# A change to a kernel

A Trainium2 kernel in Tile for eight cores. Each change is traced through the code before it is run; then its result is given, and at the end why.

## The inputs

From the reference program:

~~~python
kernel_name = 'mk_conv_attn_hybrid_d2_conv_nchw512_r4_6087c5'
~~~

The reference program's inputs, by name, type and shape, before any split over the cores:

~~~text
x: bfloat16 [32, 128, 32, 32]
L0_conv_gn_w: bfloat16 [128]
L0_conv_gn_b: bfloat16 [128]
L0_conv_qkv_w: bfloat16 [384, 128]
L0_conv_qkv_b: bfloat16 [384]
L0_conv_proj_w: bfloat16 [128, 128]
L0_conv_proj_b: bfloat16 [128]
L1_attn_in_proj_w: bfloat16 [384, 128]
L1_attn_in_proj_b: bfloat16 [384]
L1_attn_out_w: bfloat16 [128, 128]
L1_attn_out_b: bfloat16 [128]
L1_attn_ln1_g: bfloat16 [128]
L1_attn_ln1_b: bfloat16 [128]
L1_attn_w1: bfloat16 [512, 128]
L1_attn_b1: bfloat16 [512]
L1_attn_w2: bfloat16 [128, 512]
L1_attn_b2: bfloat16 [128]
L1_attn_ln2_g: bfloat16 [128]
L1_attn_ln2_b: bfloat16 [128]
L1_ffn_kernel: bfloat16 [128, 128]
L1_ffn_bias: bfloat16 [128]
L1_ffn_input_scale: bfloat16 [1]
L1_ffn_kernel_scale: bfloat16 [1]
L1_ffn_output_grad_scale: bfloat16 [1]
~~~

## The kernel

This version passes the check below.

~~~python
import numpy as np
import ml_dtypes
from concourse import mybir
import concourse.bass as bass
from concourse.kernels.custom_comms.mesh import tile_mesh_allgather_device
from concourse.libnrt import ArmIdentity, get_dma_mask_from_physical
F32 = mybir.dt.float32
BF = mybir.dt.bfloat16
U16 = mybir.dt.uint16
I32 = mybir.dt.int32
A = mybir.AluOpType
AF = mybir.ActivationFunctionType
ET = mybir.EngineType
AX = mybir.AxisListType
NB = 4
CH = 512
def input_shard_spec():
    return {"x": (("core_a", "core_b", "hbm"), None, None, None)}
GAP = 2
LIVE = 8
PACE = 3
HEAD = 18
LAM = 1.0
HOLD = 1200
ALT = 100
HALVED = set()
PIECES3 = [(NB - 1, 0, 512), (NB - 1, 512, 1024)]
WARM = (8, 2, 2, 0)
RC_MAX = 1e25
RC_MIN = 1e-25
def _const_arrays():
    bf = ml_dtypes.bfloat16
    ident = np.eye(128, dtype=np.float32)
    cen = ident - 1.0 / 128
    sel = np.zeros((128, 2, 32), np.float32)
    for s in range(2):
        sel[:, s, 16 * s:16 * s + 16] = 1.0 / 128
    sc = np.zeros((128, 8), np.float32)
    for g in range(8):
        sc[16 * g, g] = 1.0
    cb = np.concatenate([ident, cen, sel.reshape(128, 64), sc], axis=1).astype(bf)
    grp = np.kron(np.eye(32), np.full((4, 4), 0.25)).astype(np.float32)
    c = np.arange(128)
    me = (((c >> 4) & 1) == 0).astype(np.float32)
    cf = np.concatenate([grp, me[:, None], 1 - me[:, None]], axis=1).astype(np.float32)
    return cb, cf
class Model:
    def __init__(self):
        self.e = {"pe": 0.0, "act": 0.0, "dve": 0.0, "pool": 0.0}
        self.t = 0.0
        self.out = 0.0
        self.slots = {"G": [0.0] * 8}
        self.used = []
        self.pool = True
    def begin(self, t):
        self.t = self.out = t
        self.used = []
    def slot(self, kind):
        q = self.slots[kind]
        f = q.pop(0)
        f = f if f < 1e11 else self.e["pe"] + 900
        q.append(1e12)
        self.e["pe"] = max(self.e["pe"], f)
        self.used.append((kind, q, len(q) - 1))
    def pe(self, cost):
        self.e["pe"] = max(self.e["pe"], self.t) + cost
    def op(self, eng, cost, after="pe"):
        t0 = max(self.t, self.e["pe"] + 170) if after == "pe" else self.out
        self.e[eng] = max(self.e[eng], t0) + cost
        self.out = max(self.out, self.e[eng] + 60)
    def fin(self, eng, cost):
        return max(self.e[eng], max(self.t, self.e["pe"] + 170)) + cost
    def end(self):
        self.out = max(self.out, self.e["pe"])
        for k, q in self.slots.items():
            for i, v in enumerate(q):
                if v == 1e12:
                    q[i] = self.out
        return self.out
def kernel(tc, ins, outs):
    nc = tc.nc
    out = outs[0]
    PS = bass.MemoryType.PSUM
    arms = {ArmIdentity(k, n=128).logical: ArmIdentity(k, n=128) for k in range(128)}
    cb_np, cf_np = _const_arrays()
    cb_d = nc.inline_tensor(cb_np, name="cst_bf")
    cf_d = nc.inline_tensor(cf_np, name="cst_f")
    M = Model()
    from contextlib import ExitStack
    with ExitStack() as es:
        P = lambda name, bufs, **k: es.enter_context(tc.tile_pool(name=name, bufs=bufs, **k))
        wp = P("wp", 1)
        bigp = P("big", 3)
        sl = P("sl", 1)
        class Sel:
            def __init__(self, pool):
                self.pool = pool
            def tile(self, shape, dt, tag, name, **k):
                if not safe[0]:
                    return self.pool.tile(shape, dt, tag=tag, name=name, **k)
                tag = {"zsq1": "zsq", "zsq2": "zsq", "zsq3": "zsq", "zsq4": "zsq", "z2": "z", "z3": "z", "z4": "z",
                       "aT": "zsq", "y": "q", "qE512": "zsq", "Pn": "hh", "sd": "hh", "y2": "On", "t2": "u", "yq": "k", "qw512": "xh"}.get(tag, tag)
                return sl.tile(shape, dt, tag="s" + tag, name="s" + name)
        safe = [False]
        big = Sel(bigp)
        wk = Sel(P("wk", 2))
        sm = Sel(P("sm", 4))
        psG = P("psG", 8, space=PS)
        V, S, T, GP = nc.vector, nc.scalar, nc.tensor, nc.gpsimd
        def G(shape=(128, 512), dt=F32):
            M.slot("G")
            return psG.tile(list(shape), dt, tag="G", name="g")
        def mm(o, l, r, start=True, stop=True):
            n = 1
            for d in r.shape[1:]:
                n *= d
            M.pe(max(25, n * 0.515))
            T.matmul(o, l, r, start=start, stop=stop)
        def tr(o, i):
            M.pe(66)
            T.transpose(o, i, ident)
        def evac(o, p, bias=None, relu=False):
            n = 1
            for d in o.shape[1:]:
                n *= d
            ca, cd = 50 + .83 * n + (94 if bias is not None else 0), 64 + 1.04 * n + (60 if bias is not None else 0)
            if M.fin("act", ca) <= M.fin("dve", cd):
                M.op("act", ca)
                if bias is None:
                    S.copy(o, p)
                else:
                    S.activation(o, p, AF.Relu if relu else AF.Identity, bias=bias)
            else:
                M.op("dve", cd)
                if bias is None:
                    V.tensor_copy(o, p)
                elif relu:
                    V.tensor_scalar(o, p, bias, 0.0, A.add, A.max)
                else:
                    V.tensor_scalar(o, p, bias, None, A.add)
        def tt(o, a, b, op):
            w = o.shape[-1] / 512
            fp = max(M.e["pool"], M.out) + 50 + 1060 * w
            fd = max(M.e["dve"], M.out) + (1 + LAM) * (60 + 300 * w)
            if fp < fd and M.pool and not safe[0]:
                M.op("pool", 50 + 1060 * w, "out")
                GP.tensor_tensor(o, a, b, op)
            else:
                M.op("dve", 60 + 300 * w, "out")
                V.tensor_tensor(o, a, b, op)
        def evac_sq(z, zsq, p, bias):
            w = z.shape[-1] / 512
            cd, ca, cs, cp = 120 + 540 * w, 144 + 427 * w, 60 + 300 * w, 50 + 1060 * w
            d0, a0 = M.fin("dve", cd), M.fin("act", ca)
            z0 = min(a0, d0) + 60
            zc = ca if a0 <= d0 else cd
            both = max(a0, d0) + LAM * (ca + cd)
            sdve = max(M.e["dve"] if a0 <= d0 else d0, z0) + cs + LAM * (zc + cs)
            spool = max(M.e["pool"], z0) + cp + LAM * zc if M.pool else 1e15
            if safe[0] or both < min(sdve, spool):
                M.op("dve", cd)
                V.tensor_scalar(z, p, bias, None, A.add)
                M.op("act", ca)
                S.activation(zsq, p, AF.Square, bias=bias)
            else:
                evac(z, p, bias)
                if spool < sdve:
                    M.op("pool", cp, "out")
                    GP.tensor_tensor(zsq, z, z, A.mult)
                else:
                    M.op("dve", cs, "out")
                    V.tensor_tensor(zsq, z, z, A.mult)
        S.preload_act_table_set("natural_log_exp_and_others")
        xs = [wp.tile([128, 1024], BF, name=f"xs{b}") for b in range(NB)]
        cb = wp.tile([128, 328], BF, name="cb")
        cf = wp.tile([128, 130], F32, name="cf")
        wqkv = wp.tile([128, 3, 128], BF, name="wqkv")
        rowsg = wp.tile([2, 128], BF, name="rowsg")
        dm = wp.tile([128, 512], BF, name="dm")
        tc.keep_in_program_order(V.memset(dm[:], 0.0))
        rows0 = wp.tile([4, 128], BF, name="rows0")
        rows1 = wp.tile([14, 128], BF, name="rows1")
        wpr = wp.tile([128, 128], BF, name="wpr")
        xv = [ins["x"][b].rearrange("c h w -> c (h w)") for b in range(NB)]
        nc.sync.dma_start(out=xs[0][:, 0:512], in_=xv[0][:, 0:512])
        nc.scalar.dma_start(out=xs[0][:, 512:1024], in_=xv[0][:, 512:1024])
        nc.sync.dma_start(out=wqkv[:], in_=ins["L0_conv_qkv_w"].rearrange("(t o) c -> o t c", t=3))
        nc.sync.dma_start(out=cf[:], in_=cf_d[:])
        nc.scalar.dma_start(out=cb[:], in_=cb_d[:])
        tc.keep_in_program_order(nc.gpsimd.dma_start(out=rowsg[0:1, :], in_=ins["L0_conv_gn_w"].rearrange("(t c) -> t c", t=1)))
        nc.gpsimd.dma_start(out=rowsg[1:2, :], in_=ins["L0_conv_gn_b"].rearrange("(t c) -> t c", t=1))
        nc.sync.dma_start(out=wpr[:], in_=ins["L0_conv_proj_w"][:, :])
        ri = {"L0_conv_gn_w": 0, "L0_conv_gn_b": 1}
        def load_rows(tile, src, engs):
            r0 = 0
            for i, (nm, n) in enumerate(src):
                ri[nm] = r0
                engs[i % len(engs)].dma_start(out=tile[r0:r0 + n, :], in_=ins[nm].rearrange("(t c) -> t c", t=n))
                r0 += n
        load_rows(rows0, [("L0_conv_qkv_b", 3), ("L0_conv_proj_b", 1)], [nc.scalar])
        nc.sync.dma_start(out=xs[1][:], in_=xv[1])
        win = wp.tile([128, 3, 128], BF, name="win")
        wo = wp.tile([128, 128], BF, name="wo")
        w1 = wp.tile([128, 4, 128], BF, name="w1")
        w2 = wp.tile([128, 512], BF, name="w2")
        wf = wp.tile([128, 128], BF, name="wf")
        scb = wp.tile([128, 2], BF, name="scb")
        nc.sync.dma_start(out=win[:], in_=ins["L1_attn_in_proj_w"].rearrange("(t o) c -> o t c", t=3))
        load_rows(rows1, [("L1_attn_in_proj_b", 3), ("L1_attn_out_b", 1), ("L1_attn_ln1_g", 1), ("L1_attn_ln1_b", 1),
                          ("L1_attn_b1", 4), ("L1_attn_b2", 1), ("L1_attn_ln2_g", 1), ("L1_attn_ln2_b", 1), ("L1_ffn_bias", 1)],
                  [nc.gpsimd, nc.sync])
        nc.sync.dma_start(out=wo[:], in_=ins["L1_attn_out_w"][:, :])
        nc.sync.dma_start(out=w1[:], in_=ins["L1_attn_w1"].rearrange("(t o) c -> o t c", t=4))
        nc.sync.dma_start(out=w2[:], in_=ins["L1_attn_w2"][:, :])
        nc.sync.dma_start(out=wf[:], in_=ins["L1_ffn_kernel"][:, :])
        nc.gpsimd.dma_start(out=scb[:, 0:1], in_=ins["L1_ffn_input_scale"].rearrange("(a b) -> a b", a=1).to_broadcast([128, 1]))
        nc.gpsimd.dma_start(out=scb[:, 1:2], in_=ins["L1_ffn_kernel_scale"].rearrange("(a b) -> a b", a=1).to_broadcast([128, 1]))
        for b in range(2, NB):
            nc.sync.dma_start(out=xs[b][:], in_=xv[b])
        ident = cb[:, 0:128]
        cen = cb[:, 128:256]
        grp = cf[:, 0:128]
        me, mo = cf[:, 128:129], cf[:, 129:130]
        def sel(s):
            return cb[:, 256 + 32 * s:288 + 32 * s]
        ones = wp.tile([128, 1], BF, name="ones")
        V.memset(ones[:], 1.0)
        epsc = wp.tile([128, 1], F32, name="epsc")
        V.memset(epsc[:], 1e-5)
        sel8 = wp.tile([128, 8, 128], BF, name="sel8")
        rcall = wp.tile([128, 2 * NB, 36], F32, name="rcall")
        cols = {}
        def columns(rows, key):
            n = rows.shape[0]
            pc = G((128, n), BF)
            tc.keep_in_program_order(T.transpose(pc[:], rows[:], cb[0:n, 0:n]))
            colb = wp.tile([128, n], BF, name="colb" + key)
            colf = wp.tile([128, n], F32, name="colf" + key)
            tc.keep_in_program_order(V.tensor_copy(colf[:], pc[:]))
            if key != "g":
                V.tensor_copy(colb[:], pc[:])
            cols[key] = (colb, colf)
        def ck(nm):
            return "g" if "_gn_" in nm else "0" if nm.startswith("L0") else "1"
        def cB(nm, k=0, n=1):
            return cols[ck(nm)][0][:, ri[nm] + k:ri[nm] + k + n]
        def cF(nm, k=0, n=1):
            return cols[ck(nm)][1][:, ri[nm] + k:ri[nm] + k + n]
        scale0 = 128.0 ** -0.5
        W = {}
        gnst = [None] * NB
        def gnstats(b):
            st = sm.tile([128, 12], F32, tag="st", name="st")
            tc.keep_in_program_order(V.bn_stats(st[:, 0:6], xs[b][:, 0:512]))
            tc.keep_in_program_order(V.bn_stats(st[:, 6:12], xs[b][:, 512:1024]))
            mv = sm.tile([128, 2], F32, tag="mv", name="mv")
            V.bn_aggr(mv[:], st[:])
            V.scalar_tensor_tensor(mv[:, 1:2], mv[:, 0:1], mv[:, 0:1], mv[:, 1:2], A.mult, A.add)
            M.op("dve", 1450, "out")
            gnst[b] = mv
        gnc = [None] * NB
        gpr = [None] * NB
        vts = [None] * NB
        pts = {}
        def gn(b):
            mv = gnst[b]
            pm = G((128, 2))
            mm(pm[:], grp, mv[:])
            gm = sm.tile([128, 2], F32, tag="gm", name="gm")
            V.tensor_copy(gm[:], pm[:])
            ng = sm.tile([128, 1], F32, tag="ng", name="ng")
            V.scalar_tensor_tensor(ng[:], gm[:, 0:1], gm[:, 0:1], gm[:, 1:2], A.mult, A.subtract)
            M.op("dve", 200)
            rl = sm.tile([128, 1], F32, tag="rl", name="rl")
            S.activation(rl[:], ng[:], AF.Ln, bias=epsc[:], scale=-1.0)
            S.activation(rl[:], rl[:], AF.Exp, scale=-0.5)
            M.op("act", 340, "out")
            gw = cF("L0_conv_gn_w")
            mw = sm.tile([128, 1], F32, tag="mw", name="mw")
            V.tensor_scalar(mw[:], gm[:, 0:1], gw, -1.0, A.mult, A.mult)
            bbb = sm.tile([128, 1], BF, tag="bbb", name="bbb")
            V.tensor_scalar(bbb[:], mw[:], rl[:], cF("L0_conv_gn_b"), A.mult, A.add)
            L = sm.tile([128, 128], BF, tag="L", name="L")
            V.tensor_scalar(L[:], W["g0f"][:], rl[:], gw, A.mult, A.mult)
            asc = sm.tile([128, 1], F32, tag="asc", name="asc")
            V.tensor_scalar(asc[:], rl[:], W["gws"][:], None, A.mult)
            M.op("dve", 800, "out")
            yield
            g = big.tile([128, 1024], BF, tag="gp", name="gp")
            ps = [G(), G()]
            pb = G((128, 2))
            mm(pb[:, 0:1], W["g0b"][:], bbb[:])
            mm(ps[0][:], L[:], xs[b][:, 0:512])
            mm(pb[:, 1:2], W["r0b"][:], bbb[:])
            mm(ps[1][:], L[:], xs[b][:, 512:1024])
            be = sm.tile([128, 1], F32, tag="be", name="be")
            V.tensor_scalar(be[:], pb[:, 0:1], W["bqk"][:], asc[:], A.add, A.mult)
            M.op("dve", 150)
            V.tensor_scalar(g[:, 0:512], ps[0][:], asc[:], be[:], A.mult, A.add)
            M.op("dve", 660)
            S.activation(g[:, 512:1024], ps[1][:], AF.Identity, bias=be[:], scale=asc[:])
            M.op("act", 660)
            c1 = sm.tile([128, 1], F32, tag="c1", name="c1")
            V.tensor_scalar(c1[:], pb[:, 1:2], W["c0"][:], None, A.add)
            M.op("dve", 130)
            gnc[b] = c1
            gpr[b] = g
            yield
            yield from gn_v(b, rl)
        def gn_v(b, rl):
            R = sm.tile([128, 128], BF, tag="R", name="R")
            V.tensor_scalar(R[:], W["r0f"][:], rl[:], cF("L0_conv_gn_w"), A.mult, A.mult)
            vt = big.tile([128, 8, 129], BF, tag="vt", name="vt")
            (V if safe[0] else GP).memset(vt[:, :, 128:129], 1.0)
            for h in range(2):
                p = G()
                for j in range(4):
                    m = h * 4 + j
                    mm(p[:, j * 128:(j + 1) * 128], xs[b][:, m * 128:(m + 1) * 128], R[:])
                evac(vt[:, h * 4:(h + 1) * 4, 0:128], p[:].rearrange("p (j c) -> p j c", j=4))
                if h == 0:
                    yield
            vts[b] = vt
        def start0():
            pin = tc.keep_in_program_order
            xb = xs[0]
            pd = G()
            def warm(k, n=512):
                for _ in range(k):
                    pin(T.matmul(pd[:, 0:n], dm[:, 0:128], dm[:, 0:n], start=True, stop=True))
            def pm(o, l, r):
                pin(T.matmul(o, l, r, start=True, stop=True))
            warm(WARM[0])
            st = sm.tile([128, 12], F32, tag="st", name="st")
            pin(V.bn_stats(st[:, 0:6], xb[:, 0:512]))
            pin(V.bn_stats(st[:, 6:12], xb[:, 512:1024]))
            mv = sm.tile([128, 2], F32, tag="mv", name="mv")
            pin(V.bn_aggr(mv[:], st[:]))
            pin(V.scalar_tensor_tensor(mv[:, 1:2], mv[:, 0:1], mv[:, 0:1], mv[:, 1:2], A.mult, A.add))
            pq = G((128, 128))
            pm(pq[:], wqkv[:, 0, :], wqkv[:, 1, :])
            g0f = wp.tile([128, 128], F32, name="g0f")
            g0b = wp.tile([128, 128], BF, name="g0b")
            pin(S.copy(g0f[:], pq[:]))
            pin(S.copy(g0b[:], pq[:]))
            pgr = G((128, 2))
            pm(pgr[:], grp, mv[:])
            gm = sm.tile([128, 2], F32, tag="gm", name="gm")
            pin(V.tensor_copy(gm[:], pgr[:]))
            ng = sm.tile([128, 1], F32, tag="ng", name="ng")
            pin(V.scalar_tensor_tensor(ng[:], gm[:, 0:1], gm[:, 0:1], gm[:, 1:2], A.mult, A.subtract))
            columns(rowsg, "g")
            pt = G((128, 128), BF)
            pin(T.transpose(pt[:], wpr[:], ident))
            warm(WARM[1], 256)
            wprT = wp.tile([128, 128], BF, name="wprT")
            pin(S.copy(wprT[:], pt[:]))
            rl = sm.tile([128, 1], F32, tag="rl", name="rl")
            pin(S.activation(rl[:], ng[:], AF.Ln, bias=epsc[:], scale=-1.0))
            pin(S.activation(rl[:], rl[:], AF.Exp, scale=-0.5))
            gw = cF("L0_conv_gn_w")
            mw = sm.tile([128, 1], F32, tag="mw", name="mw")
            pin(V.tensor_scalar(mw[:], gm[:, 0:1], gw, -1.0, A.mult, A.mult))
            columns(rows0, "0")
            gws = wp.tile([128, 1], F32, name="gws")
            pin(V.tensor_scalar(gws[:], gw, scale0, None, A.mult))
            pr = G((128, 128))
            pm(pr[:], wqkv[:, 2, :], wprT[:])
            warm(WARM[2], 256)
            pk = G((128, 2))
            pm(pk[:, 0:1], wqkv[:, 1, :], cB("L0_conv_qkv_b", 0))
            pm(pk[:, 1:2], wprT[:], cB("L0_conv_qkv_b", 2))
            bbb = sm.tile([128, 1], BF, tag="bbb", name="bbb")
            pin(V.tensor_scalar(bbb[:], mw[:], rl[:], cF("L0_conv_gn_b"), A.mult, A.add))
            L = sm.tile([128, 128], BF, tag="L", name="L")
            pin(V.tensor_scalar(L[:], g0f[:], rl[:], gw, A.mult, A.mult))
            bqk = wp.tile([128, 1], F32, name="bqk")
            pin(V.tensor_copy(bqk[:], pk[:, 0:1]))
            asc = sm.tile([128, 1], F32, tag="asc", name="asc")
            pin(S.activation(asc[:], rl[:], AF.Copy, scale=gws[:]))
            r0f = wp.tile([128, 128], F32, name="r0f")
            r0b = wp.tile([128, 128], BF, name="r0b")
            pin(S.copy(r0f[:], pr[:]))
            pin(S.copy(r0b[:], pr[:]))
            pb = G((128, 2))
            ps = [G((128, 256)), G((128, 256)), G()]
            pm(pb[:, 0:1], g0b[:], bbb[:])
            pm(ps[0][:], L[:], xb[:, 0:256])
            pm(ps[1][:], L[:], xb[:, 256:512])
            pm(ps[2][:], L[:], xb[:, 512:1024])
            be = sm.tile([128, 1], F32, tag="be", name="be")
            pin(V.tensor_scalar(be[:], pb[:, 0:1], bqk[:], asc[:], A.add, A.mult))
            g = big.tile([128, 1024], BF, tag="gp", name="gp")
            pin(V.tensor_scalar(g[:, 0:256], ps[0][:], asc[:], be[:], A.mult, A.add))
            pin(S.activation(g[:, 256:512], ps[1][:], AF.Identity, bias=be[:], scale=asc[:]))
            pin(V.tensor_scalar(g[:, 512:1024], ps[2][:], asc[:], be[:], A.mult, A.add))
            warm(WARM[3], 256)
            gpr[0] = g
            W.update(g0f=g0f, g0b=g0b, gws=gws, wprT=wprT, r0f=r0f, r0b=r0b, bqk=bqk)
            M.e.update(pe=7300.0, act=7700.0, dve=8300.0)
            M.slots["G"][:] = [7600.0] * 8
            M.out = 7700.0
            return pb, pk, bbb, rl
        def start0_v(pb, pk, bbb, rl):
            mm(pb[:, 1:2], W["r0b"][:], bbb[:])
            c0 = wp.tile([128, 1], F32, name="c0")
            V.tensor_scalar(c0[:], pk[:, 1:2], cF("L0_conv_proj_b"), None, A.add)
            c1 = sm.tile([128, 1], F32, tag="c1", name="c1")
            V.tensor_scalar(c1[:], pb[:, 1:2], c0[:], None, A.add)
            M.op("dve", 260)
            W["c0"] = c0
            gnc[0] = c1
            yield from gn_v(0, rl)
        def score0(b, c):
            PT = big.tile([128, 8, 512], BF, tag="PT", name="PT", bufs=3)
            pts[b, c] = PT
            if safe[0]:
                for n in range(4):
                    n0 = c * 512 + n * 128
                    ph = [G(), G()]
                    mx = sm.tile([128, 2], F32, tag="mx0", name="mx0")
                    for h in range(2):
                        mm(ph[h][:], gpr[b][:, n0:n0 + 128], xs[b][:, h * 512:(h + 1) * 512])
                        V.tensor_reduce(mx[:, h:h + 1], ph[h][:], op=A.max, axis=AX.X)
                    V.tensor_scalar(mx[:, 0:1], mx[:, 0:1], mx[:, 1:2], -1.0, A.max, A.mult)
                    Pn = wk.tile([128, 1024], BF, tag="Pn", name="Pn")
                    for h in range(2):
                        S.activation(Pn[:, h * 512:(h + 1) * 512], ph[h][:], AF.Exp, bias=mx[:, 0:1])
                    p = G((128, 8, 128), BF)
                    for m in range(8):
                        tr(p[:, m, :], Pn[:, m * 128:(m + 1) * 128])
                    V.tensor_copy(PT[:, :, n * 128:(n + 1) * 128], p[:])
                return
            for m in range(0, 8, 2):
                for h in range(2):
                    p = G()
                    mm(p[:], xs[b][:, (m + h) * 128:(m + h + 1) * 128], gpr[b][:, c * 512:(c + 1) * 512])
                    S.activation(PT[:, m + h, :], p[:], AF.Exp)
                    M.op("act", 478)
                yield
        def prep():
            GP.tensor_copy(sel8[:], cb[:, 320:328].unsqueeze(2).to_broadcast([128, 8, 128]))
            M.op("pool", 1000, "out")
            columns(rows1, "1")
            pw = G((128, 384), BF)
            for t in range(3):
                tr(pw[:, t * 128:(t + 1) * 128], win[:, t, :])
            winT = wp.tile([128, 384], BF, name="winT")
            evac(winT[:], pw[:])
            yield
            pw = G((128, 384))
            mm(pw[:], cen, winT[:])
            wq = wp.tile([128, 128], BF, name="wq")
            V.tensor_scalar(wq[:], pw[:, 0:128], 0.25, None, A.mult)
            wkv = wp.tile([128, 256], BF, name="wkv")
            evac(wkv[:], pw[:, 128:384])
            bq = wp.tile([128, 1], F32, name="bq")
            V.tensor_scalar(bq[:], cF("L1_attn_in_proj_b", 0), 0.25, None, A.mult)
            M.op("dve", 300, "out")
            yield
            pw = G((128, 512), BF)
            for t in range(4):
                tr(pw[:, t * 128:(t + 1) * 128], w1[:, t, :])
            w1T = wp.tile([128, 512], BF, name="w1T")
            evac(w1T[:], pw[:])
            pw = G((128, 128))
            mm(pw[:], wo[:], cen)
            cwo = wp.tile([128, 128], BF, name="cwo")
            evac(cwo[:], pw[:])
            yield
            w1g = wp.tile([128, 512], BF, name="w1g")
            V.tensor_scalar(w1g[:], w1T[:], cF("L1_attn_ln1_g"), None, A.mult)
            pw = G((128, 4))
            for t in range(4):
                mm(pw[:, t:t + 1], w1T[:, t * 128:(t + 1) * 128], cB("L1_attn_ln1_b"))
            b1e = wp.tile([128, 4], F32, name="b1e")
            V.tensor_tensor(b1e[:], pw[:], cF("L1_attn_b1", 0, 4), A.add)
            tmp = sm.tile([128, 1], BF, tag="tmpb", name="tmpb")
            V.tensor_scalar(tmp[:], cF("L1_attn_b2"), cF("L1_attn_ln1_b"), None, A.add)
            pw = G((128, 4))
            mm(pw[:, 0:1], cen, cB("L1_attn_out_b"), True, False)
            mm(pw[:, 0:1], cwo[:], cB("L1_attn_in_proj_b", 2), False, True)
            mm(pw[:, 1:2], cen, tmp[:])
            mm(pw[:, 2:3], cen, cB("L1_attn_ln2_b"))
            cz = wp.tile([128, 3], F32, name="cz")
            V.tensor_copy(cz[:], pw[:, 0:3])
            M.op("dve", 600)
            yield
            pw = G()
            for t in range(4):
                mm(pw[:, t * 128:(t + 1) * 128], w2[:, t * 128:(t + 1) * 128], cen)
            cw2 = wp.tile([128, 512], BF, name="cw2")
            evac(cw2[:], pw[:])
            cg1 = wp.tile([128, 128], BF, name="cg1")
            V.tensor_scalar(cg1[:], cen, cF("L1_attn_ln1_g"), None, A.mult)
            bfin = wp.tile([128, 1], F32, name="bfin")
            V.tensor_scalar(bfin[:], cF("L1_ffn_bias"), cF("L1_attn_ln2_b"), None, A.add)
            M.op("dve", 300)
            yield
            sc = wp.tile([128, 2], F32, name="sc")
            V.tensor_copy(sc[:], scb[:])
            s2 = wp.tile([128, 2], F32, name="s2")
            V.tensor_tensor(s2[:, 0:1], sc[:, 0:1], sc[:, 0:1], A.mult)
            V.tensor_scalar(s2[:, 1:2], s2[:, 0:1], 1e-5, None, A.mult)
            sin = wp.tile([128, 1], F32, name="sin")
            V.scalar_tensor_tensor(sin[:], sc[:, 0:1], -1.0, sc[:, 0:1], A.mult, A.max)
            isk = wp.tile([128, 1], F32, name="isk")
            V.reciprocal(isk[:], sc[:, 1:2])
            ky = wp.tile([128, 128], BF, name="ky")
            V.tensor_scalar(ky[:], wf[:], isk[:], None, A.mult)
            kq = wp.tile([128, 128], BF, name="kq")
            quant(kq[:], ky[:], [128, 128])
            kqs = wp.tile([128, 128], BF, name="kqs")
            V.tensor_scalar(kqs[:], kq[:], sin[:], sc[:, 1:2], A.mult, A.mult)
            M.op("dve", 1000, "out")
            W.update(wq=wq, wk=wkv[:, 0:128], wv=wkv[:, 128:256], bq=bq, cwo=cwo, cz=cz, w1g=w1g, b1e=b1e,
                     cw2=cw2, cg1=cg1, g2=cF("L1_attn_ln2_g"), bfin=bfin, s2=s2, kq=kqs)
        def quant(o, y, shape):
            E = wk.tile(shape, BF, tag="qE" + str(shape[1]), name="qE")
            V.tensor_scalar(E[:].bitcast(U16), y.bitcast(U16), 0x7F80, None, A.bitwise_and)
            V.tensor_scalar(E[:], E[:], 2.0 ** -6, 24.0, A.max, A.mult)
            M.op("dve", 410, "out")
            w_ = wk.tile(shape, BF, tag="qw" + str(shape[1]), name="qw")
            tt(w_[:], y, E[:], A.add)
            tt(w_[:], w_[:], E[:], A.subtract)
            V.tensor_scalar(o, w_[:], 448.0, -448.0, A.min, A.max)
            M.op("dve", 205, "out")
        def ln_apply(o, z, zsq, eps=None, scl=1.0, g=None):
            n = z.shape[-1]
            pv = G((128, 64))
            for s in range(2):
                for j in range(4):
                    c = (j * 128 + s * 64) if n == 512 else j * 64
                    M.pe(10)
                    T.matmul(pv[32 * j:32 * j + 32, :], sel(s), zsq[:, c:c + 64], start=s == 0, stop=s == 1)
            rs = sm.tile([128, 64], F32, tag="rs", name="rs")
            S.activation(rs[:], pv[:], AF.Ln, bias=epsc[:] if eps is None else eps, scale=scl)
            M.op("act", 200)
            rb = sm.tile([128, 64], BF, tag="rb", name="rb")
            S.activation(rb[:], rs[:], AF.Exp, scale=-0.5)
            M.op("act", 105, "out")
            yield
            pbc = G((128, n))
            for q in range(n // 64):
                mm(pbc[:, q * 64:(q + 1) * 64], sel8[:, q * 512 // n, :], rb[:])
            w = n / 512
            fa = M.fin("dve", 70 + 535 * w)
            fc = M.fin("act", 50 + 428 * w) + 60
            fb = min(max(M.e["dve"], fc) + 60 + 300 * w, max(M.e["pool"], fc) + 50 + 1060 * w)
            if fb + ALT < fa and not safe[0]:
                rbc = wk.tile([128, n], BF, tag="rbc", name="rbc")
                if g is None:
                    S.copy(rbc[:], pbc[:])
                else:
                    S.activation(rbc[:], pbc[:], AF.Copy, scale=g)
                M.op("act", 50 + 428 * w + (0 if g is None else 94))
                tt(o, z, rbc[:], A.mult)
            elif g is None:
                V.tensor_tensor(o, pbc[:], z, A.mult)
                M.op("dve", 70 + 535 * w)
            else:
                V.scalar_tensor_tensor(o, pbc[:], g, z, A.mult, A.mult)
                M.op("dve", 70 + 535 * w)
            yield
        def av0(b, c, On, rc0):
            for h in range(2):
                p = G((128, 2, 129))
                for jj in range(2):
                    n = h * 2 + jj
                    for m in range(8):
                        mm(p[:, jj, :], pts[b, c][:, m, n * 128:(n + 1) * 128], vts[b][:, m, :], m == 0, m == 7)
                rc = rc0[:, h * 2:h * 2 + 2].unsqueeze(2)
                V.reciprocal(rc, p[:, :, 128:129])
                V.tensor_tensor(On[:, h * 2:h * 2 + 2, :], p[:, :, 0:128], rc.to_broadcast([128, 2, 128]), A.mult)
                M.op("dve", 420)
                yield
        osb = [wp.tile([128, 1024], BF, name=f"osb{b}") for b in range(NB)]
        v1s = [wp.tile([128, 4, 8, 17], BF, name=f"v1_{i}") for i in range(4)]
        for v1 in v1s:
            GP.memset(v1[:, :, :, 16:17], 1.0)
        def stageC(b, c):
            tk = slice(c * CH, (c + 1) * CH)
            rc0 = rcall[:, b * 2 + c, :]
            yield from score0(b, c)
            On = wk.tile([128, 4, 128], BF, tag="On", name="On")
            yield from av0(b, c, On, rc0)
            t = wk.tile([128, CH], BF, tag="t", name="t", bufs=LIVE)
            p = G()
            on_pe = M.e["dve"] - M.e["act"] > 500
            if on_pe:
                mm(p[:], ident, xs[b][:, tk], True, False)
            for j in range(4):
                mm(p[:, j * 128:(j + 1) * 128], On[:, j, :], ident, j == 0 and not on_pe, j == 3)
            if on_pe:
                S.activation(t[:], p[:], AF.Identity, bias=gnc[b][:])
                M.op("act", 571)
            else:
                V.scalar_tensor_tensor(t[:], p[:], gnc[b][:], xs[b][:, tk], A.add, A.add)
                M.op("dve", 660)
            yield
            p = G()
            mm(p[:], cen, t[:])
            zsq = wk.tile([128, CH], BF, tag="zsq1", name="zsq")
            S.activation(zsq[:], p[:], AF.Square)
            M.op("act", 478)
            u = wk.tile([128, CH], BF, tag="u", name="u", bufs=4)
            yield
            yield from ln_apply(u[:], t[:], zsq)
            q = wk.tile([128, CH], BF, tag="q", name="q")
            p = G()
            mm(p[:], W["wq"][:], u[:])
            evac(q[:], p[:], W["bq"][:])
            k = wk.tile([128, CH], BF, tag="k", name="k")
            p = G()
            mm(p[:], W["wk"], u[:])
            evac(k[:], p[:])
            q2 = wk.tile([128, 2, CH], BF, tag="q2", name="q2")
            V.tensor_scalar(q2[:, 0, :], q[:], me, None, A.mult)
            V.tensor_scalar(q2[:, 1, :], q[:], mo, None, A.mult)
            M.op("dve", 460, "out")
            yield
            if safe[0]:
                v1 = wk.tile([128, 4, 8, 17], BF, tag="v1", name="v1")
                V.memset(v1[:, :, :, 16:17], 1.0)
            else:
                v1 = v1s[(b * 2 + c) % 4]
            p = G()
            for j in range(4):
                mm(p[:, j * 128:(j + 1) * 128], u[:, j * 128:(j + 1) * 128], W["wv"])
            evac(v1[:, :, :, 0:16], p[:].rearrange("p (b h d) -> p b h d", b=4, h=8))
            yield
            pe = wk.tile([128, 4, 256], BF, tag="pe", name="pe")
            if safe[0]:
                for r in range(4):
                    p = G((128, 256))
                    for bl in range(4):
                        for w in range(4):
                            t0 = bl * 128 + w * 32
                            for j in range(2):
                                c0_ = bl * 64 + j * 32
                                T.matmul(p[32 * w:32 * w + 32, c0_:c0_ + 32], q2[32 * r:32 * r + 32, j, t0:t0 + 32],
                                         k[32 * r:32 * r + 32, t0:t0 + 32], start=True, stop=True)
                    sv = p[:].rearrange("p (g k) -> p g k", g=8)
                    mx = sm.tile([128, 8, 1], F32, tag="mx1", name="mx1")
                    V.tensor_reduce(mx[:, :, 0], sv, op=A.max, axis=AX.X)
                    d = wk.tile([128, 8, 32], F32, tag="sd", name="sd")
                    V.tensor_tensor(d[:], sv, mx[:].to_broadcast([128, 8, 32]), A.subtract)
                    eb = wk.tile([128, 256], BF, tag="eb", name="eb")
                    S.activation(eb[:], d[:].rearrange("p g k -> p (g k)"), AF.Exp)
                    V.transpose(pe[:, r, :], eb[:])
            for rp in range(0 if safe[0] else 2):
                ph = [G((128, 256)), G((128, 256))]
                for bl in range(4):
                    for w in range(4):
                        for rr in range(2):
                            r = rp * 2 + rr
                            t0 = bl * 128 + w * 32
                            M.pe(8)
                            T.matmul(ph[rr][32 * w:32 * w + 32, bl * 64:bl * 64 + 64].rearrange("p (j q) -> p j q", j=2),
                                     k[32 * r:32 * r + 32, t0:t0 + 32], q2[32 * r:32 * r + 32, :, t0:t0 + 32],
                                     start=True, stop=True)
                for rr in range(2):
                    S.activation(pe[:, rp * 2 + rr, :], ph[rr][:], AF.Exp)
                    M.op("act", 265)
                yield
            at = wk.tile([128, 4, 128], BF, tag="at", name="at")
            for wpi in range(2):
                ph = [G((128, 8, 17)), G((128, 8, 17))]
                for h in range(8):
                    for bl in range(4):
                        for ww in range(2):
                            w = wpi * 2 + ww
                            q0 = bl * 64 + (h % 2) * 32
                            M.pe(5)
                            T.matmul(ph[ww][32 * bl:32 * bl + 32, h, :], pe[32 * w:32 * w + 32, h // 2, q0:q0 + 32],
                                     v1[32 * w:32 * w + 32, bl, h, :], start=True, stop=True)
                for ww in range(2):
                    w = wpi * 2 + ww
                    rc = rc0[:, 4 + 8 * w:12 + 8 * w].unsqueeze(2)
                    V.reciprocal(rc, ph[ww][:, :, 16:17])
                    V.tensor_tensor(at[:, w, :].rearrange("p (h d) -> p h d", h=8), ph[ww][:, :, 0:16],
                                    rc.to_broadcast([128, 8, 16]), A.mult)
                    M.op("dve", 310)
                yield
            p = G((128, 4, 128), BF)
            for w in range(4):
                tr(p[:, w, :], at[:, w, :])
            aT = wk.tile([128, CH], BF, tag="aT", name="aT")
            ao, ai = aT[:].rearrange("p (b w q) -> p w b q", b=4, w=4), p[:].rearrange("p w (b q) -> p w b q", b=4)
            if M.fin("act", 478) + ALT < M.fin("dve", 335):
                S.copy(ao, ai)
                M.op("act", 478)
            else:
                V.tensor_copy(ao, ai)
                M.op("dve", 335)
            yield
            if (b, c) in HALVED and not safe[0]:
                mid[b, c] = (u, aT, t)
            else:
                yield from tail(b, c, u, aT, t, 0, CH)
        mid = {}
        def tail(b, c, u, aT, t, lo, n):
            tk = slice(c * CH + lo, c * CH + lo + n)
            us, ts = u[:, lo:lo + n], t[:, lo:lo + n]
            h = "" if n == CH else "h"
            def tl(tag, bufs=2):
                return wk.tile([128, n], BF, tag=tag + h, name=tag, **({"bufs": bufs} if n == CH else {}))
            p = G((128, n))
            mm(p[:], cen, us, True, False)
            mm(p[:], W["cwo"][:], aT[:, lo:lo + n], False, True)
            z, zsq = tl("z2"), tl("zsq2")
            evac_sq(z[:], zsq[:], p[:], W["cz"][:, 0:1])
            xh = tl("xh", 3)
            yield
            yield from ln_apply(xh[:], z[:], zsq)
            hh = wk.tile([128, 4, n], BF, tag="hh" + h, name="hh")
            for f in range(4):
                p = G((128, n))
                mm(p[:], W["w1g"][:, f * 128:(f + 1) * 128], xh[:])
                evac(hh[:, f, :], p[:], W["b1e"][:, f:f + 1], True)
                if f % 2:
                    yield
            p = G((128, n))
            mm(p[:], W["cg1"][:], xh[:], True, False)
            for f in range(4):
                mm(p[:], W["cw2"][:, f * 128:(f + 1) * 128], hh[:, f, :], False, f == 3)
            z, zsq = tl("z3"), tl("zsq3")
            evac_sq(z[:], zsq[:], p[:], W["cz"][:, 1:2])
            y2 = tl("y2")
            yield
            yield from ln_apply(y2[:], z[:], zsq, g=W["g2"])
            t2 = tl("t2", 3)
            M.begin(M.t)
            tt(t2[:], y2[:], ts, A.add)
            yield
            p = G((128, n))
            mm(p[:], cen, t2[:])
            z, zsq = tl("z4"), tl("zsq4")
            evac_sq(z[:], zsq[:], p[:], W["cz"][:, 2:3])
            y = tl("y")
            yield
            yield from ln_apply(y[:], z[:], zsq, eps=W["s2"][:, 1:2], scl=W["s2"][:, 0:1])
            yq = tl("yq")
            M.begin(M.t)
            quant(yq[:], y[:], [128, n])
            yield
            p = G((128, n))
            mm(p[:], W["kq"][:], yq[:])
            V.scalar_tensor_tensor(osb[b][:, tk], p[:], W["bfin"][:], t2[:], A.add, A.add)
            M.op("dve", 120 + 540 * n / 512)
        recv = [nc.dram_tensor(f"recv{b}", [7, 128, 1024], BF) for b in range(NB)]
        sall = [nc.dram_tensor(f"sall{b}", [8, 128, 1024], BF) for b in range(NB)]
        recv_s = wp.tile([128, 7, 512], BF, name="recv_s")
        def rv(b, q, lo, hi):
            q = slice(0, 7) if q is None else q - 1
            return recv_s[:, q, lo - 512:hi - 512] if b == NB - 1 and lo >= 512 else recv[b][q, :, lo:hi]
        fmine = wp.tile([128, 16], BF, name="fmine")
        fall = wp.tile([128, 8, 16], BF, name="fall")
        fi = wp.tile([1, 1], I32, name="fi")
        pieces = [(b, 0, 1024) for b in range(NB - 2)] + [(NB - 2, 0, 512), (NB - 2, 512, 1024)] + PIECES3
        with tc.collective(replica_groups=[list(range(8))], shared_outs=[r[:] for r in recv] + [recv_s[:], fall[:]], sems=len(pieces) + 1) as cc:
            def send(i):
                b, lo, hi = pieces[i]
                for arm in tc.SwitchCoreId([ET.Pool, ET.SP], n=128):
                    r = arm.logical % 8
                    if r:
                        dst = arms[arm.logical - r]
                        cc.remote_dma(rv(b, r, lo, hi), osb[b][:, lo:hi], remote_sem=cc.sems[i], pid=dst.pa.pnc,
                                      routing_id=arm.pa.rid, dma_engine_mask=get_dma_mask_from_physical(arm.pa.phys, dst.pa.phys))
                    else:
                        if i == 0:
                            cc.wait_entry_barrier(synchronizes=[])
                        n = sum(bin(get_dma_mask_from_physical(arms[arm.logical + q].pa.phys, arm.pa.phys)).count("1") for q in range(1, 8))
                        ov = lambda q: out[4 * q + b].rearrange("c h w -> c (h w)")[:, lo:hi]
                        nc.sync.dma_start(out=ov(0), in_=osb[b][:, lo:hi])
                        cc.wait_inc(cc.sems[i], n, acquire=[rv(b, None, lo, hi)])
                        src = rv(b, None, lo, hi)
                        if src.tensor.name != recv_s[:].tensor.name:
                            src = src.rearrange("q c f -> c q f")
                        nc.sync.dma_start(out=out.rearrange("(q b) c h w -> b c q (h w)", b=NB)[b, :, 1:8, lo:hi], in_=src)
            flags = {}
            def flag():
                f = wp.tile([128, 2], F32, name="fl")
                V.tensor_reduce(f[:, 0:1], rcall[:], op=A.max, axis=AX.XY)
                V.tensor_reduce(f[:, 1:2], rcall[:], op=A.min, axis=AX.XY)
                V.tensor_scalar(f[:, 0:1], f[:, 0:1], RC_MAX, None, A.is_gt)
                V.tensor_scalar(f[:, 1:2], f[:, 1:2], RC_MIN, None, A.is_lt)
                V.tensor_tensor(fmine[:], f[:, 0:1].to_broadcast([128, 16]), f[:, 1:2].to_broadcast([128, 16]), A.max)
                M.op("dve", 1200, "out")
                cc.remote_dma_broadcast_einops(fall[:], fmine[:], remote_sem=cc.sems[len(pieces)], repeat="R p f -> S p R f")
            def flag_in():
                cc.wait_inc(cc.sems[len(pieces)], 16, acquire=[fall[:]])
                p = G((1, 128))
                mm(p[:], ones[:], fall[:].rearrange("p r f -> p (r f)"))
                fm = wp.tile([1, 1], F32, name="fm")
                V.tensor_reduce(fm[:], p[:], op=A.max, axis=AX.X)
                V.tensor_copy(fi[:], fm[:])
                M.op("dve", 300)
            class Job:
                def __init__(self, kind, b, c, gen, kind0="G"):
                    self.kind, self.b, self.c, self.gen = kind, b, c, gen
                    self.ready, self.idx, self.need = 0.0, 0, kind0
            sent = 0
            fin = set()
            queue = []
            def flush(now):
                while queue and queue[0][1] + HOLD < now:
                    send(queue.pop(0)[0])
            def step(j):
                nonlocal sent
                M.begin(j.ready)
                try:
                    j.need = next(j.gen) or "G"
                    j.idx += 1
                    j.ready = M.end()
                    return True
                except StopIteration:
                    M.end()
                    j.idx = 10 ** 6
                    if j.kind == "C" and (j.b, j.c) in mid:
                        for lo in (0, 256):
                            x = Job("T", j.b, j.c, tail(j.b, j.c, *mid[j.b, j.c], lo, 256))
                            x.ready, x.idx, x.lo = M.out, HEAD, lo
                            cj.append(x)
                        cj.remove(j)
                        j.kind = "H"
                    if j.kind in "CT":
                        for x in range(4 if j.kind == "C" else 2):
                            fin.add((j.b, j.c * 4 + x + (j.lo // 128 if j.kind == "T" else 0)))
                        while sent < len(pieces):
                            b, lo, hi = pieces[sent]
                            if all((b, x) in fin for x in range(lo // 128, hi // 128)):
                                queue.append((sent, M.out))
                                sent += 1
                            else:
                                break
                    return False
            M.begin(0.0)
            s0v = start0()
            g0 = Job("N", 0, 0, start0_v(*s0v))
            cj = [Job("C", b, c, stageC(b, c)) for b in range(NB) for c in range(2)]
            for j in cj:
                j.ready = M.out
            g0.ready = M.out
            M.begin(M.e["dve"])
            gnstats(1)
            s1 = M.out
            step(cj[0])
            while step(g0):
                pass
            pj = Job("P", 0, 0, prep())
            pj.ready = M.e["pe"]
            gj = {b: Job("N", b, 0, gn(b)) for b in range(1, NB)}
            stats = [2]
            gj[1].ready = s1 + 900
            gdone = {0}
            pdone = False
            while any(j.idx < 10 ** 6 for j in cj):
                cand = []
                nlive = sum(0 < j.idx < 10 ** 6 for j in cj)
                for i, j in enumerate(cj):
                    if j.idx >= 10 ** 6:
                        continue
                    if j.b not in gdone:
                        continue
                    if j.idx == 0 and (nlive >= LIVE or (i >= 3 and cj[i - 3].idx < 6)):
                        continue
                    if i and j.kind == "C" and cj[i - 1].idx < j.idx + GAP:
                        continue
                    if j.kind == "T" and any(x.kind == "C" and x.idx < j.idx + GAP for x in cj):
                        continue
                    if j.idx >= 8 and not pdone:
                        continue
                    cand.append((min(i, 7) * PACE + j.idx, j))
                for b, j in gj.items():
                    if j.idx < 10 ** 6 and b < stats[0] and b - 1 in gdone and cj[2 * b - 2].idx >= 1:
                        cand.append((2 * b * PACE - 6 + j.idx, j))
                if not pdone and cj[0].idx >= 2:
                    cand.append((2 + j.idx, pj))
                def start(j):
                    return max(j.ready, M.e["pe"], M.slots[j.need][0])
                s0 = min(start(j) for _, j in cand)
                pri, j = min((x for x in cand if start(x[1]) <= s0 + 150), key=lambda x: x[0])
                M.pool = sum(x.idx < 10 ** 6 for x in cj) > 2
                while stats[0] < NB and cj[0].idx >= 2 and gj[stats[0]].b <= len(gdone):
                    b = stats[0]
                    M.begin(M.e["pe"])
                    gnstats(b)
                    gj[b].ready = M.end()
                    stats[0] += 1
                flush(M.e["pe"])
                alive = step(j)
                if j.kind in "CTH" and not flags and all(x.idx >= 16 for x in cj):
                    flags[0] = True
                    M.begin(j.ready)
                    flag()
                    M.end()
                if all(x.idx == 10 ** 6 for x in cj):
                    flush(1e12)
                if j.kind in "CTH" and len(flags) == 1 and cj[-1].idx >= 27:
                    flags[1] = True
                    M.begin(j.ready)
                    flag_in()
                    M.end()
                if not alive and j.kind == "N":
                    gdone.add(j.b)
                if not alive and j.kind == "P":
                    pdone = True
        bad = nc.values_load(fi[0:1, 0:1], engines=[ET.PE, ET.Activation, ET.DVE, ET.Pool, ET.SP], min_val=0, max_val=128,
                             skip_runtime_bounds_check_because="only compared with zero")
        with tc.If(bad > 0):
            safe[0] = True
            for b in range(NB):
                M.begin(0.0)
                gnstats(b)
                for _ in gn(b):
                    pass
                for c in range(2):
                    for _ in stageC(b, c):
                        pass
                tile_mesh_allgather_device(tc, sall[b][:], osb[b][:], "R p f -> S R p f", replica_groups=[list(range(8))])
                for q in range(8):
                    nc.scalar.dma_start(out=out[4 * q + b].rearrange("c h w -> c (h w)"), in_=sall[b][q])
~~~

## The check

Each version is built for the chip and then run in the instruction-level simulator with its race detector on. The run must end, and the outputs must be finite and agree with the reference within bounds. A version can fail by a data race, a semaphore race, a deadlock, NaN or inf, wrong values, a read of memory that it has not written, or a refusal by the build. The simulator fills memory that was never written with NaN and refuses most reads of bytes that still belong to an earlier tile. Tile gives a tile its slot at its first write; tiles of one tag take their slots in the order in which the code first writes them, while other ready work may be reordered; a deadlock over slots is found when the kernel is built. The race detector takes semaphore waits and drains, with what follows from them, as order. Queue order serves between TensorE's matmuls and transposes, except in the row-tile case below; on another engine it does not order a compute instruction's write after an earlier compute instruction's read, whatever the distance. It also counts as data races, when nothing orders them, two engines on one PSUM bank and 32-partition quadrant, reads included; two matmuls from different row tiles of one tiling mode into one bank and quadrant; and two Pool instructions in which different Q7 cores both read or both write the same 16 partitions, the cores being counted from each operand's start partition. A wait on an engine's compute instruction covers its earlier compute instructions. Most reads of SBUF or PSUM bytes last written under another tensor's name are refused, padding included.

## Change 1, to the kernel above

~~~diff
--- before.py
+++ after.py
@@ -857,6 +857,7 @@
             pdone = False
             while any(j.idx < 10 ** 6 for j in cj):
                 cand = []
+                pace = PACE if any(x.idx < 8 for x in cj) else 1
                 nlive = sum(0 < j.idx < 10 ** 6 for j in cj)
                 for i, j in enumerate(cj):
                     if j.idx >= 10 ** 6:
@@ -871,7 +872,7 @@
                         continue
                     if j.idx >= 8 and not pdone:
                         continue
-                    cand.append((min(i, 7) * PACE + j.idx, j))
+                    cand.append((min(i, 7) * pace + j.idx, j))
                 for b, j in gj.items():
                     if j.idx < 10 ** 6 and b < stats[0] and b - 1 in gdone and cj[2 * b - 2].idx >= 1:
                         cand.append((2 * b * PACE - 6 + j.idx, j))
~~~

### Trace

1. The diff has two hunks, both in the tracing loop. The first adds `pace = PACE if any(x.idx < 8 for x in cj) else 1`. The second replaces `PACE` by `pace` in `cand.append((min(i, 7) * pace + j.idx, j))`. Neither touches an instruction, operand, shape, semaphore or send directly. What moves is the order in which the code writes the segments of the eight stageC jobs, and with it the first-write order of `G` (8 PSUM slots) and how the first writes of `k`, `q2`, `pe`, `u`, `xh`, `hh`, `z3`, `t2` fall among them.

2. When does it switch? `any(x.idx < 8 ...)` is true while job 7 is below 8. A finished job has idx 10**6. With PACE 3 the preferred spacing is three segments, so at the switch the ideal state for jobs 0..7 is 29, 26, 23, 20, 17, 14, 11, 8. The real state also depends on `start(x[1]) <= s0 + 150`.

3. What spacing survives? The guard `cj[i - 1].idx < j.idx + GAP` with GAP = 2 blocks a job unless its predecessor is two ahead, so after a step the gap is at least 1. When job i runs segment s, job i-b is therefore at s+1+b or more. With pace 1, the keys i + idx become level exactly at gap 1.

4. Segment numbers from the yields: 0-3 score0, 4-5 av0, 6 `t`, 7 `zsq1`, 8-9 LN and `u`, 10 `q`, `k`, `q2`, 11 `v1`, 12-13 `pe`, 14-15 `at`, 16 `aT`, 17 `z2`, 18-19 `xh`, 20-21 `hh`, 22 `z3`, 23-24 `y2`, 25 `t2`, 26 `z4`, 27-28 `y`, 29 `yq`, 30 the final matmul and `osb`.

5. Is the static `v1s[(b * 2 + c) % 4]` overwritten early? Job i writes it in segment 11, job i-4 last reads in 15. The guard gives job i-4 idx at least 16. Segment 15 is already in the code, so the data stays right.

6. Tags with exact margins: `xh` (bufs 3) is written in 19 and read to 22, with job i-3 at 23 or more. `hh` spans 20-22 and `z3` spans 22-24, both within two buffers. `at` spans 14-16. These hold at gap 1.

7. Is `pe` (2 buffers, 12 to 15) short? From the state of step 2, job 7 goes to 12, job 6 to 14, job 5 to 15, and job 7 may then trace segment 12 before job 5's segment 15. Job 7's exps wait for job 5, holding two `G` slots. Job 5's segment 15 uses its own `pe` and later `G` tiles that need nothing from job 7's exp, so it can run as reordered ready work. Job 7's segment 14 comes only after job 5 is past 16. There is no cycle here. `k` and `q2` overlap by at most one segment in the same way.

8. Is `t2 = tl("t2", 3)` short? It is written in 25 by `tt(t2[:], y2[:], ts, A.add)` and last read in 30 by `V.scalar_tensor_tensor(osb[b][:, tk], p[:], W["bfin"][:], t2[:], A.add, A.add)`. Job 3 takes job 0's slot. At level key 29 the jobs 0..3 stand at 29, 28, 27, 26, job 3 having traced its `t2` write. Job 0 steps to 30 (key 30), job 1 to 29, job 2 to 28. Job 3, key 29, has predecessor 28 >= 28, so it beats job 0 and traces segment 26.

9. What follows? Segment 26 has `p = G((128, n))` and `mm(p[:], cen, t2[:])`. That `G` tile's first write needs job 3's `t2`, which needs job 0's slot, released only after job 0's segment 30. Segment 30 needs its own `G` tile, written in code later, so after job 3's. The cycle is closed: reordering cannot lift a later `G` tile over an earlier one. At spacing 3, job 0 would have finished long before.

10. Does the ready window avoid it? Readiness can let job 0 end first, but the same pattern returns for jobs 1/4, 2/5, 3/6 and 4/7. `quant` in segment 29 delays readiness for 30, which favours the younger job. When `G` slots bind, starts coincide and the key decides. The exact modelled times are not summed here, so the order is likely rather than certain.

11. Forecast: no new race or wrong data appears. The fault met first would be a slot deadlock at the build, between three `t2` slots and the order of `G`. A pass would rest on model times keeping `t2` jobs three apart by more than the guard requires.

Verdict before the run: it deadlocks (chance of passing: 30 in 100).

### Result

The version deadlocked.

~~~text
concourse.bass_interp.DeadlockException: Deadlock detected!
Tile t2_3896 (needed by I-3897, InstTensorTensor from kernel.py::147) is waiting for a slot of tag 't2' (without tag= or offset=, a tile's tag is its name) of pool 'wk' (bufs=3); all of that tag's slots are held by t2_2791, t2_3717, t2_3796.
If the tiles on a line above must be live at the same time, raise bufs= for their tag or give some of them another tag.
Core 0, ins I-3964, InstMatmult from kernel.py::118 deadlocked waiting for instruction I-3897, InstTensorTensor from kernel.py::147 to complete in instruction I-3964
Core 0, ins I-3967, InstTensorScalarPtr from kernel.py::140 deadlocked waiting for instruction I-3964, InstMatmult from kernel.py::118 to complete in instruction I-3967
Core 0, ins I-3968, InstTensorTensor from kernel.py::172 deadlocked waiting for instruction I-3967, InstTensorScalarPtr from kernel.py::140 to complete in instruction I-3968
Core 0, ins I-3971, InstTensorTensor from kernel.py::147 deadlocked waiting for instruction I-3897, InstTensorTensor from kernel.py::147 to start in instruction I-3971
Core 0, ins I-3973, InstMatmult from kernel.py::118 deadlocked waiting for instruction I-3964, InstMatmult from kernel.py::118 to start in instruction I-3973
Core 0, ins I-3974, InstActivation from kernel.py::132 deadlocked waiting for instruction I-3973, InstMatmult from kernel.py::118 to complete in instruction I-3974
Core 0, ins I-3974, InstActivation from kernel.py::132 deadlocked waiting for instruction I-3964, InstMatmult from kernel.py::118 to start in instruction I-3974
Core 0, ins I-3976, InstMatmult from kernel.py::118 deadlocked waiting for instruction I-3973, InstMatmult from kernel.py::118 to start in instruction I-3976
Core 0, ins I-3977, InstActivation from kernel.py::132 deadlocked wa
~~~

## Trying a fix

Steps 8 and 9 found it: t2_3896 is likely job 3's, t2_2791, t2_3717 and t2_3796 those of jobs 0 to 2, and I-3964 the segment-26 matmul. Tracing 26 puts only job i-4 past segment 30, so t2 needs four buffers; pace stays.

~~~diff
--- before.py
+++ after.py
@@ -730,5 +730,5 @@
             yield
             yield from ln_apply(y2[:], z[:], zsq, g=W["g2"])
-            t2 = tl("t2", 3)
+            t2 = tl("t2", 4)
             M.begin(M.t)
             tt(t2[:], y2[:], ts, A.add)
~~~

Before job i traces segment 26, GAP makes job i-4 trace 30, so no blocked G tile stands before the release. The fourth buffer adds 1 KiB per partition to a total of roughly 190 KiB. The tracing order stays the same. The risks are u, whose four buffers also exceed what GAP guarantees, and flag() now coming before some sends; the message lists only t2. Chance of passing: 83 in 100.

The patched version passed the check.

The pass confirms that a fourth `t2` buffer removes the deadlock; the patched version was not run on a chip. The patch cures the fault and keeps `pace`, giving up only SBUF. The forecast's "whose four buffers also exceed what GAP guarantees" is inverted: `u` is written in segment 9 and read to 17, while `GAP` guarantees job i-4 traced through 13. The pass does not show that a guard protects `u`; with more `bufs` for `u`, `GAP` alone could.

## Why change 1 failed

The check's rule decides the case: tiles of one tag are first written in code order, so a `G` tile whose first write waits for a slot holds back every later `G` tile, the reader that would free that slot included. Before the change, a `PACE` of 3 at every stage favoured a spacing at which the job three places ahead had normally finished. No guard in the code enforced that spacing.

On a chip. The build stops while the instructions are being ordered, so no program exists and nothing reaches a chip.

The trace in hindsight. The forecast was right. Steps 8 and 9 decided it, and they hold as a mechanism. The 0/3 pair in step 8 is an illustration, since the message does not name the jobs. Step 10 rests on model times that were not summed; the result settles its doubt, because readiness did not prevent the order. The trace did not describe how the oldest jobs stall right after the switch, when their keys exceed those of the younger ones. It did not weigh `u` either, whose four buffers rest on model times under either pace. The patched version, which changes one buffer count, passed, so this check found no second fault behind this one.

To carry over. When a change alters the order in which interleaved jobs are traced, compare each tag's `bufs` with the segments from first write to last read under the smallest spacing the guards enforce. Then check whether a waiting write stands ahead, in another tag's order, of the reader that would free the slot.
